# Reordering the Vector engine's work in the attention stage: norm statistics, scans and the running maximum are split and interleaved

A Trainium2 kernel in raw Bass, reviewed for correctness before it was run.

## The reference

~~~python
import numpy as np
import jax
import jax.numpy as jnp
def _softmax(x, axis=-1):
    return jax.nn.softmax(x, axis=axis)
def _gelu(x):
    return jax.nn.gelu(x, approximate=True)
def _silu(x):
    return jax.nn.silu(x)
def _sigmoid(x):
    return jax.nn.sigmoid(x)
def _layernorm(x, axis=-1, eps=1e-05):
    m = jnp.mean(x, axis=axis, keepdims=True)
    v = jnp.var(x, axis=axis, keepdims=True)
    return (x - m) / jnp.sqrt(v + eps)
def _scatter_add(tgt, idx, src, axis=0):
    return tgt.at[idx].add(src)
def _segment_sum(src, seg, n):
    return jax.ops.segment_sum(src, seg, n)
kernel_name = 'mk_lm_tower_d1_tok_ids1024_r4_715298'
def setup_inputs(seed: int=0):
    np.random.seed(seed)
    _w = jnp.asarray
    def _rec_inputs():
        import jax
        import jax.numpy as jnp
        _rk = jax.random.key(seed)
        x = jax.random.randint(jax.random.fold_in(_rk, 1), (16, 1024), 0, 15000, jnp.int32)
        fside_BS_expr_values = 4.61189 + 3.33308 * jax.random.normal(jax.random.fold_in(_rk, 21), (16, 1024), jnp.float32)
        return (x, fside_BS_expr_values)
    x, fside_BS_expr_values = _rec_inputs()
    def _L0_tok_setup():
        import jax, jax.numpy as jnp
        import numpy as np
        B, S, H, HID, V, NSPEC = (8, 1024, 256, 128, 15000, 5)
        EPS = 1e-12
        SLOPE = 0.01
        def _leaky(x):
            return jnp.where(x >= 0, x, SLOPE * x)
        key = jax.random.key(seed)
        ks = jax.random.split(key, 12)
        gene_ids = jax.random.randint(ks[0], (B, S), 0, V)
        cont = jax.random.uniform(ks[1], (B, S), jnp.float32, 0.0, 10.0)
        spec_mask = jax.random.uniform(ks[2], (B, S)) < 0.05
        spec_vals = -jax.random.randint(ks[3], (B, S), 1, NSPEC + 1).astype(jnp.float32)
        expr_values = jnp.where(spec_mask, spec_vals, cont)
        gene_emb = jax.random.normal(ks[4], (V, H), jnp.float32) * 0.02
        W1 = jax.random.normal(ks[5], (HID,), jnp.float32) * 0.5
        b1 = jax.random.normal(ks[6], (HID,), jnp.float32) * 0.1
        W2 = jax.random.normal(ks[7], (HID, H), jnp.float32) * 0.05
        b2 = jax.random.normal(ks[8], (H,), jnp.float32) * 0.1
        special_emb = jax.random.normal(ks[9], (NSPEC, HID), jnp.float32) * 0.02
        special_emb = special_emb.at[2].set(0.0)
        pos_emb = jax.random.normal(ks[10], (S, H), jnp.float32) * 0.02
        gamma = jnp.ones((H,), jnp.float32)
        beta = jnp.zeros((H,), jnp.float32)
        return dict(gene_ids=gene_ids, expr_values=expr_values, gene_emb=gene_emb, W1=W1, b1=b1, W2=W2, b2=b2, special_emb=special_emb, pos_emb=pos_emb, gamma=gamma, beta=beta)
    _L0_tok_all = _L0_tok_setup()
    _L0_tok_in = {k: v for k, v in _L0_tok_all.items() if k in ('gene_emb', 'W1', 'b1', 'W2', 'b2', 'special_emb', 'pos_emb', 'gamma', 'beta')}
    del _L0_tok_all
    def _L0_attn_setup():
        import jax, jax.numpy as jnp
        import numpy as np
        TWO_PI = 6.283185307179586
        key = jax.random.key(seed)
        k1, k2, k3, k4, k5, k6 = jax.random.split(key, 6)
        B, T, D = (2, 2048, 256)
        x = jax.random.normal(k1, (B, T, D), dtype=jnp.float32)
        s = 1.0 / np.sqrt(D)
        Wk = jax.random.uniform(k2, (D, D), jnp.float32, -s, s)
        Wv = jax.random.uniform(k3, (D, D), jnp.float32, -s, s)
        Wo = jax.random.uniform(k4, (D, D), jnp.float32, -s, s)
        freqs = jax.random.uniform(k5, (D,), jnp.float32, 0.0, TWO_PI)
        return {'x': x, 'Wk': Wk, 'Wv': Wv, 'Wo': Wo, 'freqs': freqs}
    _L0_attn_all = _L0_attn_setup()
    _L0_attn_in = {k: v for k, v in _L0_attn_all.items() if k in ('Wk', 'Wv', 'Wo', 'freqs')}
    del _L0_attn_all
    def _L0_ffn_setup():
        import jax, jax.numpy as jnp
        import numpy as np
        BLOCK = 32
        W_BITS = 4
        ACT_BITS = 16
        def act_qdq(x):
            qmax = 2.0 ** (ACT_BITS - 1) - 1.0
            scale = jnp.maximum(jnp.max(jnp.abs(x)) / qmax, 1e-12)
            return jnp.clip(jnp.round(x / scale), -qmax - 1.0, qmax) * scale
        def fixed_qdq_u16(x):
            scale = 1.0 / 65536.0
            return jnp.clip(jnp.round(x / scale), 0.0, 65535.0) * scale
        def lpbq_dequant(w):
            O, I = w.shape
            qmax = 2.0 ** (W_BITS - 1) - 1.0
            wb = w.reshape(O, I // BLOCK, BLOCK)
            s = jnp.maximum(jnp.max(jnp.abs(wb), axis=-1, keepdims=True) / qmax, 1e-12)
            wq = jnp.clip(jnp.round(wb / s), -qmax - 1.0, qmax) * s
            return wq.reshape(O, I)
        key = jax.random.key(seed)
        k1, k2, k3, k4 = jax.random.split(key, 4)
        B, S, H, I = (2, 1024, 256, 768)
        x = jax.random.normal(k1, (B, S, H), jnp.float32)
        w_gate = jax.random.normal(k2, (I, H), jnp.float32) * 0.02
        w_up = jax.random.normal(k3, (I, H), jnp.float32) * 0.02
        w_down = jax.random.normal(k4, (H, I), jnp.float32) * 0.02
        return {'x': x, 'w_gate': w_gate, 'w_up': w_up, 'w_down': w_down}
    _L0_ffn_all = _L0_ffn_setup()
    _L0_ffn_in = {k: v for k, v in _L0_ffn_all.items() if k in ('w_gate', 'w_up', 'w_down')}
    del _L0_ffn_all
    return {'x': x, 'fside_BS_expr_values': fside_BS_expr_values, 'L0_tok_gene_emb': _L0_tok_in['gene_emb'], 'L0_tok_W1': _L0_tok_in['W1'], 'L0_tok_b1': _L0_tok_in['b1'], 'L0_tok_W2': _L0_tok_in['W2'], 'L0_tok_b2': _L0_tok_in['b2'], 'L0_tok_special_emb': _L0_tok_in['special_emb'], 'L0_tok_pos_emb': _L0_tok_in['pos_emb'], 'L0_tok_gamma': _L0_tok_in['gamma'], 'L0_tok_beta': _L0_tok_in['beta'], 'L0_attn_Wk': _L0_attn_in['Wk'], 'L0_attn_Wv': _L0_attn_in['Wv'], 'L0_attn_Wo': _L0_attn_in['Wo'], 'L0_attn_freqs': _L0_attn_in['freqs'], 'L0_ffn_w_gate': _L0_ffn_in['w_gate'], 'L0_ffn_w_up': _L0_ffn_in['w_up'], 'L0_ffn_w_down': _L0_ffn_in['w_down']}
def reference(x, fside_BS_expr_values, L0_tok_gene_emb, L0_tok_W1, L0_tok_b1, L0_tok_W2, L0_tok_b2, L0_tok_special_emb, L0_tok_pos_emb, L0_tok_gamma, L0_tok_beta, L0_attn_Wk, L0_attn_Wv, L0_attn_Wo, L0_attn_freqs, L0_ffn_w_gate, L0_ffn_w_up, L0_ffn_w_down):
    import jax
    import jax.numpy as jnp
    def _L0_tok_ref(gene_ids, expr_values, gene_emb, W1, b1, W2, b2, special_emb, pos_emb, gamma, beta):
        import jax, jax.numpy as jnp
        import numpy as np
        B, S, H, HID, V, NSPEC = (8, 1024, 256, 128, 15000, 5)
        EPS = 1e-12
        SLOPE = 0.01
        def _leaky(x):
            return jnp.where(x >= 0, x, SLOPE * x)
        x = expr_values
        special = x < 0
        mapped = jnp.clip(-(x.astype(jnp.int32) + 1), 0, NSPEC - 1)
        spec_e = special_emb[mapped]
        cont_e = _leaky(x[..., None] * W1 + b1)
        h = jnp.where(special[..., None], spec_e, cont_e)
        expr_e = _leaky(h) @ W2 + b2
        emb = gene_emb[gene_ids] + expr_e + pos_emb[None, :, :]
        mu = jnp.mean(emb, axis=-1, keepdims=True)
        var = jnp.mean(jnp.square(emb - mu), axis=-1, keepdims=True)
        out = (emb - mu) * jax.lax.rsqrt(var + EPS) * gamma + beta
        return out
    def _L0_attn_ref(x, Wk, Wv, Wo, freqs):
        import jax, jax.numpy as jnp
        import numpy as np
        TWO_PI = 6.283185307179586
        B, T, C = x.shape
        k_real = x @ Wk.T
        v_real = x @ Wv.T
        v = v_real.astype(jnp.complex64)
        t = jnp.arange(T, dtype=jnp.float32)
        rotors = jnp.exp(1j * (t[:, None] * freqs[None, :])).astype(jnp.complex64)
        memory_trace = jnp.cumsum(v * rotors[None, :, :], axis=1)
        retrieved = jnp.real(memory_trace * jnp.conj(rotors)[None, :, :])
        return retrieved @ Wo.T
    def _L0_ffn_ref(x, w_gate, w_up, w_down):
        import jax, jax.numpy as jnp
        import numpy as np
        BLOCK = 32
        W_BITS = 4
        ACT_BITS = 16
        def act_qdq(x):
            qmax = 2.0 ** (ACT_BITS - 1) - 1.0
            scale = jnp.maximum(jnp.max(jnp.abs(x)) / qmax, 1e-12)
            return jnp.clip(jnp.round(x / scale), -qmax - 1.0, qmax) * scale
        def fixed_qdq_u16(x):
            scale = 1.0 / 65536.0
            return jnp.clip(jnp.round(x / scale), 0.0, 65535.0) * scale
        def lpbq_dequant(w):
            O, I = w.shape
            qmax = 2.0 ** (W_BITS - 1) - 1.0
            wb = w.reshape(O, I // BLOCK, BLOCK)
            s = jnp.maximum(jnp.max(jnp.abs(wb), axis=-1, keepdims=True) / qmax, 1e-12)
            wq = jnp.clip(jnp.round(wb / s), -qmax - 1.0, qmax) * s
            return wq.reshape(O, I)
        x = act_qdq(x)
        up = act_qdq(x @ lpbq_dequant(w_up).T)
        gate = act_qdq(x @ lpbq_dequant(w_gate).T)
        sig = fixed_qdq_u16(jax.nn.sigmoid(gate))
        gate = act_qdq(gate * sig)
        o = act_qdq(gate * up)
        return o @ lpbq_dequant(w_down).T
    h = _L0_tok_ref(x, fside_BS_expr_values, L0_tok_gene_emb, L0_tok_W1, L0_tok_b1, L0_tok_W2, L0_tok_b2, L0_tok_special_emb, L0_tok_pos_emb, L0_tok_gamma, L0_tok_beta)
    h = h + _L0_attn_ref(_layernorm(h, axis=-1), L0_attn_Wk, L0_attn_Wv, L0_attn_Wo, L0_attn_freqs)
    h = h + _L0_ffn_ref(_layernorm(h, axis=-1), L0_ffn_w_gate, L0_ffn_w_up, L0_ffn_w_down)
    return h
_drawn_inputs = setup_inputs
def setup_inputs(seed=0):
    import zlib
    import numpy as np
    out = dict(_drawn_inputs(seed))
    spreads = {'L0_tok_gamma': (1.0, 0.2), 'L0_tok_beta': (0.0, 0.1)}
    factors = {'L0_tok_special_emb': 4.471,
     'L0_ffn_w_gate': 8.0,
     'L0_ffn_w_up': 8.0,
     'L0_ffn_w_down': 8.0}
    for name, (base, spread) in spreads.items():
        noise = np.random.default_rng([zlib.crc32(name.encode()), seed]).standard_normal(out[name].shape)
        drawn = base * np.exp(spread * noise) if base else spread * noise
        out[name] = jnp.asarray(drawn.astype(out[name].dtype))
    for name, factor in factors.items():
        out[name] = (out[name] * factor).astype(out[name].dtype)
    return out
~~~

## The kernel before

This version passed the check below.

Parts that the change does not touch are left out, as marked.

~~~python
from contextlib import ExitStack
import numpy as np
import concourse.bass as bass
from concourse import mybir
ACT = mybir.ActivationFunctionType
ALU = mybir.AluOpType
AX_X = mybir.AxisListType.X
F32, F16, BF16 = mybir.dt.float32, mybir.dt.float16, mybir.dt.bfloat16
I32, I16, U16 = mybir.dt.int32, mybir.dt.int16, mybir.dt.uint16
RMAX = bass.bass_isa.ReduceOp.max
P = 128
B, T, H, HID, INNER = 16, 1024, 256, 128, 768
NSPEC = 5
N = B * T
CH = 512
TPC = CH // P
NC = N // CH
KH = H // P
KI = INNER // P
PAIR = 2
UNITS = KI // PAIR
UW = PAIR * CH
BLOCK = 32
NB = KH * KI * P // BLOCK
WW = KH * KI * P
PARTS = 3
VROWS = PARTS * PARTS + PARTS
EROWS = PARTS * NSPEC
QMAX = 32767.0
SLOPE = 0.01
MAGIC = 12582912.0
WTOP = 16384.0
TWO_PI = 2 * np.pi
PI_A = 6.28125
PI_B = float(np.floor((TWO_PI - PI_A) * 2**20) / 2**20)
PI_C = float(np.float32(TWO_PI - PI_A - PI_B))
PI_LOW = 3.1415925
class Chunk:
    def __init__(self, c, half, s2, s4):
        self.c, self.half, self.s2, self.s4 = c, half, s2, s4
class Resident:
    pass
class Scratch:
    def __init__(self, nc):
        def tensor(name, shape, dt=F32):
            return nc.dram_tensor(name, shape, dt, kind="Internal").ap()
# ... lines 47 to 81 left out
def prepare(nc, io, w, dram):
    with ExitStack() as ctx:
        def sb(name, shape, dt):
            return ctx.enter_context(nc.sbuf_tensor(name, shape, dt))
        def sem(name):
            return ctx.enter_context(nc.semaphore(name))
# ... lines 88 to 116 left out
        psG = ctx.enter_context(nc.psum_tensor("psG", [P, 512], F32))
        psX = [ctx.enter_context(nc.psum_tensor(f"psX{i}", [P, 2048], F16)) for i in range(2)]
# ... lines 119 to 126 left out
        def _(dve):
# ... lines 128 to 183 left out
            for m in range(3):
# ... lines 185 to 200 left out
                link(dve.reciprocal(wfac[:, :], wpow[:, :]))
                link(dve.tensor_scalar(wfac[:, :], wfac[:, :], WTOP, None, ALU.mult))
                link(dve.tensor_scalar(w.unscale[:, m:m + 1], wpow[:, :], 1.0 / WTOP, None, ALU.mult))
                flat = wq[:, :, :].rearrange("p b i -> p (b i)")
                link(dve.tensor_scalar(flat, flat, wfac[:, 0:1], None, ALU.mult))
                link(dve.tensor_copy(whalf[m][:, 0, :], flat))
                link(dve.tensor_tensor(whalf[m][:, 1, :], flat, whalf[m][:, 0, :], ALU.subtract), f"w{m}")
        @block.sync
        def _(sp):
            sp.dma_start(expr[:, :], io["expr"]).then_inc(expr_in, 16)
            for dst, src in ((wrow[:, :], io["w1_rows"]), (spec[:, :], io["special_t"]), (w.w2[:, :], io["w2"]),
                             (freq[:, :], io["freqs"]), (b2[:, :], io["b2"]), (w.gamma[:, :], io["gamma"]),
                             (w.beta[:, :], io["beta"]), (w.wv[:, :, :], io["wv_t"]), (w.wo[:, :, :], io["wo_t"])):
                sp.dma_start(dst, src).then_inc(small_in, 16)
            sp.dma_start(w.pos[:, :, :], io["pos"]).then_inc(table_in, 16)
            sp.dma_start(wnat[0][:, :, :], io["w_gate"]).then_inc(wnat_in, 16)
# ... lines 217 to 219 left out
            for r in range(VROWS):
                src = xpart[:, r // PARTS, :] if r < PARTS * PARTS else keep[:, :]
                sp.dma_start(dram.rows[r].rearrange("(p f) -> p f", p=P), src).then_inc(rows_out, 16)
            for r in range(PARTS):
                sp.dma_start(dram.rows[VROWS + r * NSPEC:VROWS + (r + 1) * NSPEC].rearrange("s (p f) -> p s f", p=P),
# ... lines 225 to 245 left out
        def _(act):
            act.wait_ge(dve_step, mark["angles"])
            act.activation(w.sin[:, :, :], angle[:, :, :], ACT.Sin).then_inc(sin_done, 1)
            act.activation(w.cos[:, :, :], turns[:, :, :], ACT.Sin, scale=-1.0,
                           bias=w.eps[:, 2:3]).then_inc(sin_done, 1)
            for m in range(3):
                for part in range(2):
                    n = 2 * m + part
                    act.wait_ge(turned, n + 1)
                    act.activation(w.ffn[m][:, part, :], psX[n % 2][:, 0:WW], ACT.Copy).then_inc(copied, 1)
        @block.tensor
        def _(pe):
            pe.wait_ge(dve_step, mark["leaky"])
            pe.matmul(psG[0:NSPEC, 0:H], leaky[:, :], w.w2[:, :], start=True, stop=True).then_inc(spec_done, 1)
            pe.wait_ge(ident_ready, 2)
            for m in range(3):
                outs, ins = (KI, KH) if m < 2 else (KH, KI)
                pe.wait_ge(dve_step, mark[f"w{m}"])
                for part in range(2):
                    n = 2 * m + part
                    if n >= 2:
                        pe.wait_ge(copied, n - 1)
                    for o in range(outs):
                        for i in range(ins):
                            src = (o * ins + i) * P
                            dst = (i * outs + o) * P
                            mm = pe.transpose(psX[n % 2][:, dst:dst + P], whalf[m][:, part, src:src + P],
                                              ident16[:, :])
                    mm.then_inc(turned, 1)
def attend(nc, io, w, dram):
    with ExitStack() as ctx:
        def sb(name, shape, dt=F32):
            return ctx.enter_context(nc.sbuf_tensor(name, shape, dt))
        def psum(name, cols):
            return ctx.enter_context(nc.psum_tensor(name, [P, cols], F32))
        def sem(name):
            return ctx.enter_context(nc.semaphore(name))
        ids = sb("ids", [P, 2, TPC], I32)
        vrows = sb("vrows", [P, 2, CH], BF16)
        erows = sb("erows", [P, 2, CH], BF16)
        gene = sb("gene", [P, 2, TPC, H])
        pre = sb("pre", [P, 2, CH])
        hid = sb("hid", [P, 2, CH])
        h0 = sb("h0", [P, 4, TPC, H])
        x1 = sb("x1", [P, TPC, H])
        x1t = sb("x1t", [P, KH, CH])
        spun = sb("spun", [P, 2, KH, CH])
        memory = sb("memory", [P, 2, 2, KH, CH])
        back_re = sb("back_re", [P, KH, CH])
        back_im = sb("back_im", [P, KH, CH])
        read = sb("read", [P, 2, KH, CH])
        h1 = sb("h1", [P, 2, TPC, H])
        x2 = sb("x2", [P, TPC, H])
        x2t = sb("x2t", [P, 2, KH, CH])
        chunk_max = sb("chunk_max", [P, 1])
        ps_pre, ps_turn = psum("ps_pre", CH), psum("ps_turn", CH)
        ps_emb, ps_out, ps_v = psum("ps_emb", TPC * H), psum("ps_out", TPC * H), psum("ps_v", KH * CH)
        ln_emb, ln_attn, ln_ffn = (Norm(name, sb, sem) for name in ("ln_emb", "ln_attn", "ln_ffn"))
        rows_in = [sem(f"rows_in{i}") for i in range(2)]
        gathered = [sem(f"gathered{i}") for i in range(2)]
        h1_stored = [sem(f"h1_stored{i}") for i in range(2)]
        x2_stored = [sem(f"x2_stored{i}") for i in range(2)]
        pad_zero, pool_turn, gene_pos = sem("pad_zero"), sem("pool_turn"), sem("gene_pos")
        dve_turn, pre_out = sem("dve_turn"), sem("pre_out")
        pre_done, hid_done, emb_done, sum_done = sem("pre_done"), sem("hid_done"), sem("emb_done"), sem("sum_done")
        gamma_done, h0_done = sem("gamma_done"), sem("h0_done")
        x1_turned, x1t_done, v_done = sem("x1_turned"), sem("x1t_done"), sem("v_done")
        spun_done, scan_done = sem("spun_done"), sem("scan_done")
        re_done, im_done, read_done = sem("re_done"), sem("im_done"), sem("read_done")
        out_done, h1_done = sem("out_done"), sem("h1_done")
        x2_turned, x2t_done, max_done, largest_done = sem("x2_turned"), sem("x2t_done"), sem("max_done"), sem("largest_done")
        OFFSETS = (0, 1, 2, 3, 4, 5, 6)
        UNROLL, FIRST, LAST = 4, 2, NC // 4
        block = ctx.enter_context(nc.Block())
        @block.sync
        def _(sp):
            sp.wait_ge(pad_zero, 2)
            def step(g, a, s, b, c, d, e):
                if g:
                    wait(sp, emb_done, g.c - 1)
                    wait(sp, gathered[g.s2], 16 * TPC * g.half)
                    sp.dma_start(ids[:, g.s2, :], io["ids"][g.c]).then_inc(rows_in[g.s2], 16)
                    sp.dma_start(vrows[0:VROWS, g.s2, :], dram.rows[0:VROWS, bass.ds(g.c * CH, CH)])\
                      .then_inc(rows_in[g.s2], 16)
                    sp.dma_start(erows[0:EROWS, g.s2, :], dram.rows[VROWS:VROWS + EROWS, bass.ds(g.c * CH, CH)])\
                      .then_inc(rows_in[g.s2], 16)
                if d:
                    sp.wait_ge(h1_done, d.c + 1)
                    sp.dma_start(dram.h1[d.c], h1[:, d.s2, :, :]).then_inc(h1_stored[d.s2], 16)
                    sp.wait_ge(x2t_done, KH * (d.c + 1))
                    sp.dma_start(dram.x2t[d.c], x2t[:, d.s2, :, :]).then_inc(x2_stored[d.s2], 16)
            run_steps(sp, step, OFFSETS, UNROLL, FIRST, LAST)
            for i in range(2):
                sp.wait_ge(h1_stored[i], 16 * NC // 2)
                sp.wait_ge(x2_stored[i], 16 * NC // 2)
        @block.gpsimd
        def _(pool):
            pool.memset(vrows[:, :, :], 0.0).then_inc(pad_zero, 1)
            pool.memset(erows[:, :, :], 0.0).then_inc(pad_zero, 1)
            def step(g, a, s, b, c, d, e):
                if a:
                    pool.wait_ge(gathered[a.s2], 16 * TPC * (a.half + 1))
                    pool.tensor_tensor(gene[:, a.s2, :, :], gene[:, a.s2, :, :],
                                       w.pos[:, TPC * a.s2:TPC * (a.s2 + 1), :], ALU.add).then_inc(gene_pos, 1)
                if g:
                    wait(pool, rows_in[g.s2], 16 * 3 * (g.half + 1))
                    wait(pool, sum_done, g.c - 1)
                    pool.sem_inc(pool_turn, 1)
                    for i in range(TPC):
                        pool.indirect_dma_start(gene[:, g.s2, i, :], None, io["gene_emb"],
                                                bass.IndirectOffsetOnAxis(ap=ids[:, g.s2, i:i + 1], axis=0))\
                            .then_inc(gathered[g.s2], 16)
                if s:
                    pool.wait_ge(gamma_done, s.c + 1)
                    pool.tensor_tensor(h0[:, s.s4, :, :], h0[:, s.s4, :, :],
                                       w.beta[:, :].unsqueeze(1).to_broadcast([P, TPC, H]), ALU.add)\
                        .then_inc(h0_done, 1)
                if c:
                    pool.wait_ge(scan_done, 4 * (c.c + 1))
                    wait(pool, read_done, c.c)
                    pool.tensor_tensor(back_im[:, :, :], memory[:, c.s2, 1, :, :],
                                       w.sin[:, :, CH * c.s2:CH * (c.s2 + 1)], ALU.mult).then_inc(im_done, 1)
                if c:
                    pool.wait_ge(re_done, c.c + 1)
                    pool.wait_ge(im_done, c.c + 1)
                    wait(pool, out_done, c.c - 1)
                    pool.tensor_tensor(read[:, c.s2, :, :], back_re[:, :, :], back_im[:, :, :], ALU.add)\
                        .then_inc(read_done, 1)
            run_steps(pool, step, OFFSETS, UNROLL, FIRST, LAST)
        @block.scalar
        def _(act):
            def deviation(ln, x, eps):
                act.wait_ge(ln.mv_done, TPC * (x.c + 1))
                wait(act, ln.inv_done, x.c)
                act.activation(ln.sd[:, :], ln.mv[:, :, 1], ACT.Sqrt, bias=w.eps[:, eps:eps + 1])\
                   .then_inc(ln.sd_done, 1)
            def normalise(ln, x, dst, src):
                act.wait_ge(ln.shift_done, x.c + 1)
                for i in range(TPC):
                    act.activation(dst[:, i, :], src[:, i, :], ACT.Identity, bias=ln.shift[:, i:i + 1],
                                   scale=ln.inv[:, i:i + 1]).then_inc(ln.out_done, 1)
            def step(g, a, s, b, c, d, e):
                if b:
                    deviation(ln_attn, b, 1)
                    wait(act, x1_turned, KH * b.c)
                    normalise(ln_attn, b, x1, h0[:, b.s4, :, :])
                    wait(act, v_done, b.c)
                    for h in range(KH):
                        act.wait_ge(x1_turned, KH * b.c + h + 1)
                        act.activation(x1t[:, h, :], ps_turn[:, :], ACT.Copy).then_inc(x1t_done, 1)
                if g:
                    act.wait_ge(pre_done, g.c + 1)
                    wait(act, hid_done, g.c - 1)
                    act.activation(pre[:, g.s2, :], ps_pre[:, :], ACT.Copy).then_inc(pre_out, 1)
                if d:
                    deviation(ln_ffn, d, 1)
                if a:
                    deviation(ln_emb, a, 0)
                if d:
                    wait(act, x2_turned, KH * d.c)
                    normalise(ln_ffn, d, x2, h1[:, d.s2, :, :])
                if a:
                    normalise(ln_emb, a, h0[:, a.s4, :, :], h0[:, a.s4, :, :])
                if d:
                    wait(act, x2_stored[d.s2], 16 * d.half)
                    wait(act, max_done, d.c - 1)
                    for h in range(KH):
                        act.wait_ge(x2_turned, KH * d.c + h + 1)
                        act.activation(x2t[:, d.s2, h, :], ps_turn[:, :], ACT.Copy).then_inc(x2t_done, 1)
            run_steps(act, step, OFFSETS, UNROLL, FIRST, LAST)
        @block.tensor
        def _(pe):
            def turn(src, ln, x, h, done):
                pe.wait_ge(ln.out_done, TPC * (x.c + 1))
                for i in range(TPC):
                    mm = pe.transpose(ps_turn[:, i * P:(i + 1) * P], src[:, i, h * P:(h + 1) * P], w.ident[:, :])
                mm.then_inc(done, 1)
            def step(g, a, s, b, c, d, e):
# ... lines 424 to 429 left out
                                           w.wo[:, h, :], start=(h == 0), stop=(h == KH - 1))
                    mm.then_inc(out_done, 1)
                if a:
                    pe.wait_ge(hid_done, a.c + 1)
                    wait(pe, sum_done, a.c)
                    for i in range(TPC):
                        pe.matmul(ps_emb[:, i * H:(i + 1) * H], hid[:, a.s2, i * P:(i + 1) * P], w.w2[:, :],
                                  start=True, stop=False)
                        mm = pe.matmul(ps_emb[:, i * H:(i + 1) * H], erows[:, a.s2, i * P:(i + 1) * P],
                                       w.erow[:, :], start=False, stop=True)
                    mm.then_inc(emb_done, 1)
                if g:
                    pe.wait_ge(rows_in[g.s2], 16 * 3 * (g.half + 1))
                    wait(pe, pre_out, g.c)
                    pe.matmul(ps_pre[:, :], w.vrow[:, :], vrows[:, g.s2, :], start=True, stop=True)\
                      .then_inc(pre_done, 1)
                if b:
                    for h in range(KH):
                        wait(pe, x2t_done, KH * (b.c - 2))
                        wait(pe, x1t_done, KH * b.c + h)
                        turn(x1, ln_attn, b, h, x1_turned)
                    pe.wait_ge(x1t_done, KH * (b.c + 1))
                    wait(pe, spun_done, 2 * b.c)
                    for o in range(KH):
                        for h in range(KH):
                            mm = pe.matmul(ps_v[:, o * CH:(o + 1) * CH], w.wv[:, h, o * P:(o + 1) * P], x1t[:, h, :],
                                           start=(h == 0), stop=(h == KH - 1))
                    mm.then_inc(v_done, 1)
                if d:
                    wait(pe, x1t_done, min(KH * (d.c + 3), KH * NC) if isinstance(d.c, int) else KH * (d.c + 3))
                    for h in range(KH):
                        wait(pe, x2t_done, KH * d.c + h)
                        turn(x2, ln_ffn, d, h, x2_turned)
            run_steps(pe, step, OFFSETS, UNROLL, FIRST, LAST)
        @block.vector
        def _(dve):
            def moments(ln, x, src):
                for i in range(TPC):
                    dve.bn_stats(ln.stats[:, i, :], src[:, i, :]).then_inc(ln.stats_done, 1)
                wait(dve, ln.sd_done, x.c)
                dve.wait_ge(ln.stats_done, TPC * (x.c + 1))
                dve.sem_inc(dve_turn, 1)
                for i in range(TPC):
                    dve.bn_aggr(ln.mv[:, i, :], ln.stats[:, i, :]).then_inc(ln.mv_done, 1)
            def inverse(ln, x):
                dve.wait_ge(ln.sd_done, x.c + 1)
                wait(dve, ln.out_done, TPC * x.c)
                dve.reciprocal(ln.inv[:, :], ln.sd[:, :]).then_inc(ln.inv_done, 1)
                dve.wait_ge(ln.inv_done, x.c + 1)
                dve.scalar_tensor_tensor(out=ln.shift[:, :], in0=ln.mv[:, :, 0], scalar=-1.0, in1=ln.inv[:, :],
                                         op0=ALU.mult, op1=ALU.mult).then_inc(ln.shift_done, 1)
            def step(g, a, s, b, c, d, e):
                if c:
                    dve.wait_ge(v_done, c.c + 1)
                    wait(dve, scan_done, 4 * c.c)
                    for part, table in enumerate((w.cos, w.sin)):
                        dve.tensor_tensor(spun[:, part, :, :], ps_v[:, :].rearrange("p (h t) -> p h t", h=KH),
                                          table[:, :, CH * c.s2:CH * (c.s2 + 1)], ALU.mult).then_inc(spun_done, 1)
                if e:
                    dve.wait_ge(x2t_done, KH * (e.c + 1))
                    dve.tensor_reduce(chunk_max[:, :], x2t[:, e.s2, :, :].rearrange("p h t -> p (h t)"), AX_X, ALU.max,
                                      apply_absolute_value=True).then_inc(max_done, 1)
                    dve.wait_ge(max_done, e.c + 1)
                    dve.tensor_tensor(w.largest[:, 0:1], w.largest[:, 0:1], chunk_max[:, :], ALU.max)\
                       .then_inc(largest_done, 1)
                    dve.wait_ge(largest_done, e.c + 1)
                if s:
                    dve.wait_ge(ln_emb.out_done, TPC * (s.c + 1))
                    dve.tensor_tensor(h0[:, s.s4, :, :], h0[:, s.s4, :, :],
                                      w.gamma[:, :].unsqueeze(1).to_broadcast([P, TPC, H]), ALU.mult)\
                       .then_inc(gamma_done, 1)
                if b:
                    dve.wait_ge(h0_done, b.c + 1)
                    moments(ln_attn, b, h0[:, b.s4, :, :])
                if b:
                    inverse(ln_attn, b)
                if c:
                    dve.wait_ge(spun_done, 2 * (c.c + 1))
                    wait(dve, im_done, c.c - 1)
                    for part in (1, 0):
                        for h in range(KH):
                            start = memory[:, 0, part, h, CH - 1:CH] if c.s2 else 0.0
                            dve.tensor_tensor_scan(memory[:, c.s2, part, h, :], w.ones[:, :], spun[:, part, h, :],
                                                   start, ALU.mult, ALU.add).then_inc(scan_done, 1)
                if d:
                    dve.wait_ge(out_done, d.c + 1)
                    wait(dve, h1_stored[d.s2], 16 * d.half)
                    dve.tensor_tensor(h1[:, d.s2, :, :], ps_out[:, :].rearrange("p (i h) -> p i h", h=H),
                                      h0[:, d.s4, :, :], ALU.add).then_inc(h1_done, 1)
                    dve.wait_ge(h1_done, d.c + 1)
                    moments(ln_ffn, d, h1[:, d.s2, :, :])
                if a:
                    dve.wait_ge(emb_done, a.c + 1)
                    dve.wait_ge(gene_pos, a.c + 1)
                    dve.tensor_tensor(h0[:, a.s4, :, :], ps_emb[:, :].rearrange("p (i h) -> p i h", h=H),
                                      gene[:, a.s2, :, :], ALU.add).then_inc(sum_done, 1)
                if d:
                    inverse(ln_ffn, d)
                if a:
                    dve.wait_ge(sum_done, a.c + 1)
                    moments(ln_emb, a, h0[:, a.s4, :, :])
                if c:
                    dve.wait_ge(scan_done, 4 * (c.c + 1))
                    wait(dve, read_done, c.c)
                    dve.tensor_tensor(back_re[:, :, :], memory[:, c.s2, 0, :, :],
                                      w.cos[:, :, CH * c.s2:CH * (c.s2 + 1)], ALU.mult).then_inc(re_done, 1)
                if a:
                    inverse(ln_emb, a)
                if g:
                    dve.wait_ge(pre_out, g.c + 1)
                    wait(dve, emb_done, g.c - 1)
                    dve.scalar_tensor_tensor(out=hid[:, g.s2, :], in0=pre[:, g.s2, :], scalar=SLOPE * SLOPE,
                                             in1=pre[:, g.s2, :], op0=ALU.mult, op1=ALU.max).then_inc(hid_done, 1)
            run_steps(dve, step, OFFSETS, UNROLL, FIRST, LAST)
def scales(nc, w, name, column, to_real, outs):
    scale, inverse, products = outs
    with ExitStack() as ctx:
        def sem(what):
            return ctx.enter_context(nc.semaphore(f"{name}_{what}"))
        every = ctx.enter_context(nc.sbuf_tensor(f"{name}_every", [P, 1], F32))
        reduced, dve_step = sem("reduced"), sem("step")
        block = ctx.enter_context(nc.Block())
        f = w.factor
        @block.gpsimd
        def _(pool):
            pool.partition_all_reduce(every[:, :], w.largest[:, column:column + 1], P, RMAX).then_inc(reduced, 1)
        @block.vector
        def _(dve):
            count = [0]
            def link(ins):
                count[0] += 1
                ins.then_inc(dve_step, 1)
                dve.wait_ge(dve_step, count[0])
            dve.wait_ge(reduced, 1)
            if to_real is not None:
                link(dve.tensor_tensor(every[:, :], every[:, :], f[:, to_real:to_real + 1], ALU.mult))
            link(dve.tensor_scalar(f[:, scale:scale + 1], every[:, :], 1.0 / QMAX, 1e-12, ALU.mult, ALU.max))
            link(dve.reciprocal(f[:, inverse:inverse + 1], f[:, scale:scale + 1]))
            if to_real is not None:
                link(dve.tensor_tensor(f[:, inverse:inverse + 1], f[:, inverse:inverse + 1],
                                       f[:, to_real:to_real + 1], ALU.mult))
            for dst, a, b in products:
                link(dve.tensor_tensor(f[:, dst:dst + 1], a, b, ALU.mult))
X_SCALE, X_INV = 0, 1
G_REAL, G_SCALE, G_INV = 2, 3, 4
U_REAL, U_SCALE, U_INV = 5, 6, 7
A_REAL, A_SCALE, A_INV = 8, 9, 10
O_REAL, O_SCALE, O_INV = 11, 12, 13
D_REAL = 14
NFACTOR = 15
def split_products(pe, ps, weights, xhi, xlo, c, unit, gate_col):
    for i in range(PAIR):
        o = (PAIR * unit + i) * P
        for h in range(KH):
            hi, lo = (x[:, bass.ds(c * (KH * CH) + h * CH, CH)] for x in (xhi, xlo))
            wa, wb = (weights[:, part, h * INNER + o:h * INNER + o + P] for part in range(2))
            pe.matmul(ps[:, i * CH:(i + 1) * CH], wa, hi, start=(h == 0), stop=False)
            pe.matmul(ps[:, i * CH:(i + 1) * CH], wa, lo, start=False, stop=False)
            mm = pe.matmul(ps[:, i * CH:(i + 1) * CH], wb, hi, start=False, stop=(h == KH - 1))
    return mm
def gate_up(nc, w, dram, xhi, xlo):
    with ExitStack() as ctx:
        def sb(name, shape, dt=F32):
            return ctx.enter_context(nc.sbuf_tensor(name, shape, dt))
        def sem(name):
            return ctx.enter_context(nc.semaphore(name))
# ... lines 596 to 599 left out
        ps = [ctx.enter_context(nc.psum_tensor(f"gu_ps{i}", [P, UW], F32)) for i in range(UNITS)]
# ... lines 601 to 603 left out
        mm_done, gate_max, up_out, up_max = sem("gu_mm_done"), sem("gate_max"), sem("up_out"), sem("up_max")
        largest_done = sem("gu_largest_done")
        OFFSETS, UNROLL, FIRST, LAST = (0, 1), 2, 2, NC // 2
        block = ctx.enter_context(nc.Block())
        @block.sync
        def _(sp):
            def step(q, m):
                if q:
                    wait(sp, int_done, q.c - 1)
                    sp.dma_start(xin[:, q.s2, :], dram.x2t[q.c]).then_inc(x_in[q.s2], 16)
                if m:
                    for u in range(UNITS):
# ... lines 616 to 648 left out
        def _(dve):
            def step(q, m):
                if q:
                    where = bass.ds(q.c * (KH * CH), KH * CH)
                    dve.wait_ge(int_done, q.c + 1)
                    dve.tensor_scalar(xhi[:, where], xint[:, q.s2, :], 1.0, None, ALU.mult).then_inc(hi_done, 1)
                    dve.wait_ge(hi_done, q.c + 1)
                    dve.tensor_tensor(xlo[:, where], xint[:, q.s2, :], xhi[:, where], ALU.subtract)\
                       .then_inc(lo_done, 1)
                if m:
                    wait(dve, largest_done, 2 * m.c)
                    for u in range(UNITS):
                        dve.wait_ge(mm_done, 2 * UNITS * m.c + u + 1)
                        dve.tensor_reduce(unit_max[:, u:u + 1], ps[u][:, :], AX_X, ALU.max,
                                          apply_absolute_value=True).then_inc(gate_max, 1)
                    for u in range(UNITS):
                        dve.wait_ge(up_out, UNITS * m.c + u + 1)
                        dve.tensor_reduce(unit_max[:, UNITS + u:UNITS + u + 1], up[:, u, :], AX_X, ALU.max,
                                          apply_absolute_value=True).then_inc(up_max, 1)
                    dve.wait_ge(gate_max, UNITS * (m.c + 1))
                    dve.wait_ge(up_max, UNITS * (m.c + 1))
                    for n in range(2):
                        dve.wait_ge(largest_done, 2 * m.c + n) if not isinstance(m.c, int) or m.c + n else None
                        dve.tensor_reduce(w.recent[:, n:n + 1], unit_max[:, UNITS * n:UNITS * (n + 1)], AX_X, ALU.max)\
                           .then_inc(largest_done, 1)
                    dve.wait_ge(largest_done, 2 * m.c + 2)
                    dve.tensor_tensor(w.largest[:, 1:3], w.largest[:, 1:3], w.recent[:, 0:2], ALU.max)\
                       .then_inc(w.kept, 1)
                    dve.wait_ge(w.kept, m.c + 1)
            run_steps(dve, step, OFFSETS, UNROLL, FIRST, LAST)
def gated_max(nc, w, dram, xhi, xlo):
    with ExitStack() as ctx:
        def sb(name, shape, dt=F32):
            return ctx.enter_context(nc.sbuf_tensor(name, shape, dt))
        def sem(name):
            return ctx.enter_context(nc.semaphore(name))
# ... lines 685 to 689 left out
        ps = [ctx.enter_context(nc.psum_tensor(f"gm_ps{i}", [P, UW], F32)) for i in range(UNITS)]
# ... lines 691 to 693 left out
        OFFSETS, UNROLL, FIRST, LAST = (0,), 2, 1, NC // 2
# ... lines 695 to 715 left out
        def _(dve):
            def step(m):
                for u in range(UNITS):
# ... lines 719 to 721 left out
                    dve.wait_ge(sigq_done, UNITS * m.c + u + 1)
                    dve.tensor_tensor(gated[:, u, :], gate[:, u, :], sigq[:, u, :], ALU.mult).then_inc(gated_done, 1)
                    dve.wait_ge(gated_done, UNITS * m.c + u + 1)
                    dve.tensor_reduce(unit_max[:, u:u + 1], gated[:, u, :], AX_X, ALU.max,
                                      apply_absolute_value=True).then_inc(unit_done, 1)
                dve.wait_ge(unit_done, UNITS * (m.c + 1))
                dve.tensor_reduce(w.recent[:, 0:1], unit_max[:, :], AX_X, ALU.max).then_inc(largest_done, 1)
                dve.wait_ge(largest_done, 2 * m.c + 1)
                dve.tensor_tensor(w.largest[:, 3:4], w.largest[:, 3:4], w.recent[:, 0:1], ALU.max)\
                   .then_inc(largest_done, 1)
                dve.wait_ge(largest_done, 2 * m.c + 2)
            run_steps(dve, step, OFFSETS, UNROLL, FIRST, LAST)
def hidden(nc, w, dram, xhi, xlo):
    with ExitStack() as ctx:
        def sb(name, shape, dt=F32):
            return ctx.enter_context(nc.sbuf_tensor(name, shape, dt))
        def sem(name):
            return ctx.enter_context(nc.semaphore(name))
# ... lines 740 to 747 left out
        ps = [ctx.enter_context(nc.psum_tensor(f"hd_ps{i}", [P, UW], F32)) for i in range(UNITS)]
# ... lines 749 to 753 left out
        OFFSETS, UNROLL, FIRST, LAST = (0,), 2, 1, NC // 2
# ... lines 755 to 797 left out
        def _(dve):
            def step(m):
                for u in range(UNITS):
# ... lines 801 to 804 left out
                    dve.scalar_tensor_tensor(out=gated[:, u, :], in0=sigq[:, u, :], scalar=w.factor[:, A_INV:A_INV + 1],
                                             in1=gate[:, u, :], op0=ALU.mult, op1=ALU.mult).then_inc(gated_done, 1)
                    dve.wait_ge(gated_done, UNITS * m.c + u + 1)
                    dve.wait_ge(upq_done, UNITS * m.c + u + 1)
                    wait(dve, stored[u], 16 * m.c)
                    dve.tensor_tensor(prod[:, u, :], gated[:, u, :], upq[:, u, :], ALU.mult).then_inc(prod_done, 1)
                    dve.wait_ge(prod_done, UNITS * m.c + u + 1)
                    dve.tensor_reduce(unit_max[:, u:u + 1], prod[:, u, :], AX_X, ALU.max,
                                      apply_absolute_value=True).then_inc(unit_done, 1)
                dve.wait_ge(unit_done, UNITS * (m.c + 1))
                dve.tensor_reduce(w.recent[:, 0:1], unit_max[:, :], AX_X, ALU.max).then_inc(largest_done, 1)
                dve.wait_ge(largest_done, 2 * m.c + 1)
                dve.tensor_tensor(w.largest[:, 4:5], w.largest[:, 4:5], w.recent[:, 0:1], ALU.max)\
                   .then_inc(largest_done, 1)
                dve.wait_ge(largest_done, 2 * m.c + 2)
            run_steps(dve, step, OFFSETS, UNROLL, FIRST, LAST)
def down(nc, w, dram, out):
    with ExitStack() as ctx:
        def sb(name, shape, dt=F32):
            return ctx.enter_context(nc.sbuf_tensor(name, shape, dt))
        def sem(name):
            return ctx.enter_context(nc.semaphore(name))
# ... lines 827 to 831 left out
        ps = [ctx.enter_context(nc.psum_tensor(f"dn_ps{i}", [P, TPC * H], F32)) for i in range(2)]
# ... lines 833 to 836 left out
        OFFSETS, UNROLL, FIRST, LAST = (0, 1), 2, 2, NC // 2
        block = ctx.enter_context(nc.Block())
        @block.sync
        def _(sp):
            def step(q, m):
                if q:
# ... lines 843 to 845 left out
                    wait(sp, out_stored[q.s2], 16 * q.half)
                    sp.dma_start(res[:, q.s2, :], dram.h1[q.c]).then_inc(res_in[q.s2], 16)
            run_steps(sp, step, OFFSETS, UNROLL, FIRST, LAST)
        @block.scalar
# ... lines 850 to 880 left out
        def _(dve):
            def step(q, m):
# ... lines 883 to 889 left out
                if m:
                    dve.wait_ge(mm_done, m.c + 1)
                    dve.wait_ge(res_in[m.s2], 16 * (m.half + 1))
                    dve.scalar_tensor_tensor(out=res[:, m.s2, :], in0=ps[m.s2][:, :], scalar=w.factor[:, D_REAL:D_REAL + 1],
                                             in1=res[:, m.s2, :], op0=ALU.mult, op1=ALU.add).then_inc(res_done, 1)
            run_steps(dve, step, OFFSETS, UNROLL, FIRST, LAST)
def tower(nc, io, out):
    dram = Scratch(nc)
    with ExitStack() as ctx:
        def sb(stack, name, shape, dt=F32):
            return stack.enter_context(nc.sbuf_tensor(name, shape, dt))
# ... lines 901 to 906 left out
        w.kept = ctx.enter_context(nc.semaphore("kept"))
        w.pool_turn = ctx.enter_context(nc.semaphore("hd_pool_turn"))
# ... lines 909 to 936 left out
def scales_gated(nc, w):
    with ExitStack() as ctx:
        done = ctx.enter_context(nc.semaphore("a_real_done"))
        with nc.Block() as block:
            @block.vector
            def _(dve):
                dve.tensor_scalar(w.factor[:, A_REAL:A_REAL + 1], w.factor[:, G_SCALE:G_SCALE + 1], 1.0 / 65536.0,
                                  None, ALU.mult).then_inc(done, 1)
                dve.wait_ge(done, 1)
    f = w.factor
    scales(nc, w, "sa", 3, A_REAL, (A_SCALE, A_INV, [
        (O_REAL, f[:, A_SCALE:A_SCALE + 1], f[:, U_SCALE:U_SCALE + 1])]))
def kernel(x, fside_BS_expr_values, L0_tok_gene_emb, L0_tok_W1, L0_tok_b1, L0_tok_W2, L0_tok_b2, L0_tok_special_emb,
# ... lines 950 to 981 left out
    io = {name: nc.dram_tensor(f"in_{name}", a.shape, mybir.dt.from_np(a.dtype), kind="ExternalInput").ap()
          for name, a in arrays.items()}
    out = nc.dram_tensor("out", (N, H), F32, kind="ExternalOutput").ap()
# ... lines 985 to 988 left out
~~~

## The change

The change breaks the Vector engine's per-chunk norm sequence into statistics, aggregate, inverse and shift, and spreads these pieces among the scans, the residual add, the embedding sum and the hidden activation. Each short dependent operation then has other Vector work between it and its producer, which for the inverse, the shift and the maximum's update helps to cover the semaphore round trips to itself and to the Scalar engine. The sine half of the rotation and its scan go first, and the running absolute maximum moves to the end of the step. The filler `dve_turn` increment is dropped, because the waits for the aggregates now sit in front of a neighbouring `tensor_tensor`.

~~~diff
--- before.py
+++ after.py
@@ -305,9 +305,9 @@
         gathered = [sem(f"gathered{i}") for i in range(2)]
         h1_stored = [sem(f"h1_stored{i}") for i in range(2)]
         x2_stored = [sem(f"x2_stored{i}") for i in range(2)]
         pad_zero, pool_turn, gene_pos = sem("pad_zero"), sem("pool_turn"), sem("gene_pos")
-        dve_turn, pre_out = sem("dve_turn"), sem("pre_out")
+        pre_out = sem("pre_out")
         pre_done, hid_done, emb_done, sum_done = sem("pre_done"), sem("hid_done"), sem("emb_done"), sem("sum_done")
         gamma_done, h0_done = sem("gamma_done"), sem("h0_done")
         x1_turned, x1t_done, v_done = sem("x1_turned"), sem("x1t_done"), sem("v_done")
         spun_done, scan_done = sem("spun_done"), sem("scan_done")
@@ -462,85 +462,115 @@
                         turn(x2, ln_ffn, d, h, x2_turned)
             run_steps(pe, step, OFFSETS, UNROLL, FIRST, LAST)
         @block.vector
         def _(dve):
-            def moments(ln, x, src):
+            def statistics(ln, x, src):
                 for i in range(TPC):
                     dve.bn_stats(ln.stats[:, i, :], src[:, i, :]).then_inc(ln.stats_done, 1)
+            def statistics_ready(ln, x):
                 wait(dve, ln.sd_done, x.c)
                 dve.wait_ge(ln.stats_done, TPC * (x.c + 1))
-                dve.sem_inc(dve_turn, 1)
+            def aggregate(ln, x):
                 for i in range(TPC):
                     dve.bn_aggr(ln.mv[:, i, :], ln.stats[:, i, :]).then_inc(ln.mv_done, 1)
             def inverse(ln, x):
                 dve.wait_ge(ln.sd_done, x.c + 1)
                 wait(dve, ln.out_done, TPC * x.c)
                 dve.reciprocal(ln.inv[:, :], ln.sd[:, :]).then_inc(ln.inv_done, 1)
+            def shift(ln, x):
                 dve.wait_ge(ln.inv_done, x.c + 1)
                 dve.scalar_tensor_tensor(out=ln.shift[:, :], in0=ln.mv[:, :, 0], scalar=-1.0, in1=ln.inv[:, :],
                                          op0=ALU.mult, op1=ALU.mult).then_inc(ln.shift_done, 1)
+            def scan(c, part):
+                for h in range(KH):
+                    start = memory[:, 0, part, h, CH - 1:CH] if c.s2 else 0.0
+                    dve.tensor_tensor_scan(memory[:, c.s2, part, h, :], w.ones[:, :], spun[:, part, h, :],
+                                           start, ALU.mult, ALU.add).then_inc(scan_done, 1)
             def step(g, a, s, b, c, d, e):
                 if c:
                     dve.wait_ge(v_done, c.c + 1)
                     wait(dve, scan_done, 4 * c.c)
-                    for part, table in enumerate((w.cos, w.sin)):
+                    for part, table in ((1, w.sin), (0, w.cos)):
                         dve.tensor_tensor(spun[:, part, :, :], ps_v[:, :].rearrange("p (h t) -> p h t", h=KH),
                                           table[:, :, CH * c.s2:CH * (c.s2 + 1)], ALU.mult).then_inc(spun_done, 1)
-                if e:
-                    dve.wait_ge(x2t_done, KH * (e.c + 1))
-                    dve.tensor_reduce(chunk_max[:, :], x2t[:, e.s2, :, :].rearrange("p h t -> p (h t)"), AX_X, ALU.max,
-                                      apply_absolute_value=True).then_inc(max_done, 1)
-                    dve.wait_ge(max_done, e.c + 1)
-                    dve.tensor_tensor(w.largest[:, 0:1], w.largest[:, 0:1], chunk_max[:, :], ALU.max)\
-                       .then_inc(largest_done, 1)
-                    dve.wait_ge(largest_done, e.c + 1)
+                if b:
+                    dve.wait_ge(h0_done, b.c + 1)
+                    statistics(ln_attn, b, h0[:, b.s4, :, :])
                 if s:
                     dve.wait_ge(ln_emb.out_done, TPC * (s.c + 1))
+                    if b:
+                        statistics_ready(ln_attn, b)
                     dve.tensor_tensor(h0[:, s.s4, :, :], h0[:, s.s4, :, :],
                                       w.gamma[:, :].unsqueeze(1).to_broadcast([P, TPC, H]), ALU.mult)\
                        .then_inc(gamma_done, 1)
+                elif b:
+                    statistics_ready(ln_attn, b)
                 if b:
-                    dve.wait_ge(h0_done, b.c + 1)
-                    moments(ln_attn, b, h0[:, b.s4, :, :])
-                if b:
-                    inverse(ln_attn, b)
+                    aggregate(ln_attn, b)
                 if c:
                     dve.wait_ge(spun_done, 2 * (c.c + 1))
                     wait(dve, im_done, c.c - 1)
-                    for part in (1, 0):
-                        for h in range(KH):
-                            start = memory[:, 0, part, h, CH - 1:CH] if c.s2 else 0.0
-                            dve.tensor_tensor_scan(memory[:, c.s2, part, h, :], w.ones[:, :], spun[:, part, h, :],
-                                                   start, ALU.mult, ALU.add).then_inc(scan_done, 1)
+                    scan(c, 1)
+                if b:
+                    inverse(ln_attn, b)
                 if d:
                     dve.wait_ge(out_done, d.c + 1)
                     wait(dve, h1_stored[d.s2], 16 * d.half)
                     dve.tensor_tensor(h1[:, d.s2, :, :], ps_out[:, :].rearrange("p (i h) -> p i h", h=H),
                                       h0[:, d.s4, :, :], ALU.add).then_inc(h1_done, 1)
+                if b:
+                    shift(ln_attn, b)
+                if c:
+                    scan(c, 0)
+                if d:
                     dve.wait_ge(h1_done, d.c + 1)
-                    moments(ln_ffn, d, h1[:, d.s2, :, :])
+                    statistics(ln_ffn, d, h1[:, d.s2, :, :])
                 if a:
                     dve.wait_ge(emb_done, a.c + 1)
                     dve.wait_ge(gene_pos, a.c + 1)
+                    if d:
+                        statistics_ready(ln_ffn, d)
                     dve.tensor_tensor(h0[:, a.s4, :, :], ps_emb[:, :].rearrange("p (i h) -> p i h", h=H),
                                       gene[:, a.s2, :, :], ALU.add).then_inc(sum_done, 1)
+                elif d:
+                    statistics_ready(ln_ffn, d)
                 if d:
-                    inverse(ln_ffn, d)
+                    aggregate(ln_ffn, d)
                 if a:
                     dve.wait_ge(sum_done, a.c + 1)
-                    moments(ln_emb, a, h0[:, a.s4, :, :])
+                    statistics(ln_emb, a, h0[:, a.s4, :, :])
                 if c:
                     dve.wait_ge(scan_done, 4 * (c.c + 1))
                     wait(dve, read_done, c.c)
+                    if a:
+                        statistics_ready(ln_emb, a)
                     dve.tensor_tensor(back_re[:, :, :], memory[:, c.s2, 0, :, :],
                                       w.cos[:, :, CH * c.s2:CH * (c.s2 + 1)], ALU.mult).then_inc(re_done, 1)
+                elif a:
+                    statistics_ready(ln_emb, a)
                 if a:
-                    inverse(ln_emb, a)
+                    aggregate(ln_emb, a)
+                if d:
+                    inverse(ln_ffn, d)
                 if g:
                     dve.wait_ge(pre_out, g.c + 1)
                     wait(dve, emb_done, g.c - 1)
                     dve.scalar_tensor_tensor(out=hid[:, g.s2, :], in0=pre[:, g.s2, :], scalar=SLOPE * SLOPE,
                                              in1=pre[:, g.s2, :], op0=ALU.mult, op1=ALU.max).then_inc(hid_done, 1)
+                if d:
+                    shift(ln_ffn, d)
+                if a:
+                    inverse(ln_emb, a)
+                if e:
+                    dve.wait_ge(x2t_done, KH * (e.c + 1))
+                    dve.tensor_reduce(chunk_max[:, :], x2t[:, e.s2, :, :].rearrange("p h t -> p (h t)"), AX_X, ALU.max,
+                                      apply_absolute_value=True).then_inc(max_done, 1)
+                if a:
+                    shift(ln_emb, a)
+                if e:
+                    dve.wait_ge(max_done, e.c + 1)
+                    dve.tensor_tensor(w.largest[:, 0:1], w.largest[:, 0:1], chunk_max[:, :], ALU.max)\
+                       .then_inc(largest_done, 1)
             run_steps(dve, step, OFFSETS, UNROLL, FIRST, LAST)
 def scales(nc, w, name, column, to_real, outs):
     scale, inverse, products = outs
     with ExitStack() as ctx:
~~~

## The check

The check is the build for the chip, then a run in the instruction-level simulator with its race detector on. The run must end, and the outputs must be finite and agree with the reference within bounds. The ways it can end:

A. it passes
B. a data race: two accesses to the same memory (SBUF, PSUM or DRAM) that nothing orders, a PSUM bank conflict among them
C. a semaphore race: a wait that different increments can meet, or an increment or clear that is not ordered with a wait and can change what the wait sees
D. deadlock or hang: instructions wait on each other for ever, whether the build finds the cycle, the simulator stops, or the run times out
E. NaN or inf turns up in an output or on the way
F. wrong values: finite, but they differ from the reference by more than the check allows
G. a read of memory that was never written or still holds another tile's data, or an access out of bounds
H. the build refuses the kernel: no space, an operand or instruction that the hardware rules do not allow, or a check of the builder such as low-precision accumulation
I. the chip stops the program with an error

## The review, before the run

Notation: in step t, g handles chunk t, a t-1, s t-2, b t-3, c t-4, d t-5 and e t-6. NC is 32, so the last steps run without the early stages, and t=37 holds only e.

**Deadlock.** The new Vector order was walked against the other engines.
- `inverse(ln_attn, b)` needs `sd_done`, which needs only the `aggregate` issued earlier in the step.
- `inverse(ln_ffn, d)` needs the Scalar engine to pass the attention normalise, the x1t copies and the `pre` copy. Those need `shift(ln_attn, b)`, the spun products and PE's work on a, g and b, and all the Vector parts are issued earlier.
- `inverse(ln_emb, a)` needs `deviation(ln_emb, a, 0)`, which the Scalar engine runs before it waits for the FFN shift.
- The late maximum needs x2t of chunk t-6, copied in step t-1. The Scalar engine's `wait(act, max_done, d.c - 1)` in step t needs the maximum of chunk t-7, issued in step t-1. No cycle.
- `statistics(ln_attn)` ahead of gamma needs only the previous step's `h0_done`.

**Counts.**
- Scans still give 4 increments per chunk, as 2 + 2, and `back_re` and Pool wait for `4 * (c.c + 1)`.
- `spun_done` stays at 2 per chunk. Swapping sine and cosine changes nothing, because the scan waits for both.
- Every present b, d or a reaches `statistics_ready` exactly once, through the nested `if` or the `elif`.

**Buffers.**
- `ln.stats`: the previous `inverse` waited for `sd_done`, which follows every aggregate of that chunk. Safe.
- `ln.mv` against the previous chunk's `shift`: attention is ordered through `v_done` and embedding through `ln_emb.out_done`. FFN is ordered through `out_done`, provided PE's partly hidden output block belongs to d, as its place in the step implies. Safe.
- `ln.inv` and `ln.shift`: `wait(dve, ln.out_done, TPC * x.c)` is kept. Safe.
- `h0`: a and d share a slot, since t-1 and t-5 agree modulo 4. `dve.wait_ge(h1_done, d.c + 1)` still stands between the residual add and the new sum. Safe.
- `memory`: `im_done`, and `read_done` from the previous step, protect both halves. The carry is protected by `scan_done` at `4 * c.c`. Safe.
- `x2t`: the Scalar engine overwrites a slot only after `max_done` for chunk d-2. Safe.
- PSUM: `ps_v`, `ps_out` and `ps_emb` still have one Vector reader each, and the PE handshakes shown are unchanged.

**Least trust: the running maximum.** The old block ended with `dve.wait_ge(largest_done, e.c + 1)`. The new one does not, and no visible line waits on `largest_done` any more. `chunk_max` and `w.largest` therefore have no direct guard from one chunk to the next.

In a full step many later Vector completions are waited for before the next maximum, for example `spun_done` and `stats_done`. A FIFO engine finishes the old update before those. The `max_done` wait likewise covers the read of `w.largest`.

The thin case is t=36 to t=37. The update for chunk 30 reads `chunk_max`, and the next Vector instruction is the `tensor_reduce` for chunk 31, which overwrites it. The `x2t_done` wait between them descends from a shift issued before that update. Only in-order execution protects this write-after-read. The Trainium skill's page on VectorE reports stale data for a same-engine read-after-write, and its PSUM page describes ScalarE/VectorE queues as strict FIFO. A detector that demands a semaphore for this pair would report a race. The last update of `w.largest` likewise relies on the end of the Block before Pool's all-reduce reads it.

**Build.** In steady state a `tensor_tensor` now takes four waits instead of `sem_inc` separating the waits from `bn_aggr`. In the ramp steps `bn_aggr` follows its waits directly, with Python integer values. Small risk.

**Numerics.** The same arithmetic runs on the same operands, and the maximum is order-free. No shape or index changes.

The missing maximum guard is a real weakening. The remaining accesses keep an order under in-order Vector execution, which narrowly favours a pass.

Chances: A 0.50, B 0.34, C 0.04, D 0.04, E 0.01, F 0.01, G 0.01, H 0.04, I 0.01.

Forecast: A

## The result

The version failed with a data race.

~~~text
RaceCondition: Single-core race (core 0)
WRITE(chunk_max) without proper synchronization with prior op READ(chunk_max) which is DVE instruction #1473, but this WRITE is only synchronized with DVE instructions through #1472.
Prior Instruction I-3268 : DVE TensorTensor wait:S[max_done]>=31 out=[dt.float32@largest_set:[[5, 128], [1, 1]]] in=[dt.float32@largest_set:[[5, 128], [1, 1]], dt.float32@chunk_max_set:[[1, 128], [1, 1]]] op=AluOpType.max  update:S[largest_done]++1
Current Instruction I-3270 : DVE TensorReduce wait:S[x2t_done]>=64 out=[dt.float32@chunk_max_set:[[1, 128], [1, 1]]] in=[dt.float32@x2t_set+1024:[[2048, 128], [1, 1024]]] op=AluOpType.max axis=AxisListType.X apply_absolute_value=True  update:S[max_done]++1
~~~

## The repair

A later version passed the same check. Against the failing version:

~~~diff
--- before.py
+++ after.py
@@ -555,18 +555,19 @@
                     dve.wait_ge(pre_out, g.c + 1)
                     wait(dve, emb_done, g.c - 1)
                     dve.scalar_tensor_tensor(out=hid[:, g.s2, :], in0=pre[:, g.s2, :], scalar=SLOPE * SLOPE,
                                              in1=pre[:, g.s2, :], op0=ALU.mult, op1=ALU.max).then_inc(hid_done, 1)
                 if d:
                     shift(ln_ffn, d)
                 if a:
                     inverse(ln_emb, a)
                 if e:
+                    wait(dve, largest_done, e.c)
                     dve.wait_ge(x2t_done, KH * (e.c + 1))
                     dve.tensor_reduce(chunk_max[:, :], x2t[:, e.s2, :, :].rearrange("p h t -> p (h t)"), AX_X, ALU.max,
                                       apply_absolute_value=True).then_inc(max_done, 1)
                 if a:
                     shift(ln_emb, a)
                 if e:
                     dve.wait_ge(max_done, e.c + 1)
                     dve.tensor_tensor(w.largest[:, 0:1], w.largest[:, 0:1], chunk_max[:, :], ALU.max)\
                        .then_inc(largest_done, 1)
~~~

## Why

**The fault.** `chunk_max` is one `[P, 1]` buffer that is used again for every chunk. The `tensor_reduce` writes it, and the `tensor_tensor` that updates `w.largest[:, 0:1]` reads it. Before the change, `dve.wait_ge(largest_done, e.c + 1)` followed that update, so the next write of `chunk_max` came only after the read had completed. The change moved the reduce and the update to the end of the step and dropped that wait. The update still increments `largest_done`, but no line of the stage shown in the change waits on it.

**The trips.** Stage e handles chunk t-6 in step t.
- The prior instruction waits for `max_done` at 31. That is `e.c + 1` with `e.c` = 30, so t = 36.
- The current one waits for `x2t_done` at 64. That is `KH * (e.c + 1)` with KH = 2 and `e.c` = 31, so t = 37. Its input offset of 1024 is `KH * CH`, slot 1, which fits an odd chunk.

In step 36 only d (chunk 31) and e (chunk 30) are present. The Vector engine ends that step with `shift(ln_ffn, d)`, the reduce for chunk 30, and the update. Step 37 holds only e, so the next Vector instruction is the reduce for chunk 31.

**What orders the two.** Two waits of the Vector engine matter.
- `dve.wait_ge(max_done, e.c + 1)` in step 36 proves that the reduce of chunk 30 is complete. By code order that is the Vector instruction just before the update. This matches a message that puts the update at #1473 and the known order at "through #1472".
- The `x2t_done` wait traces back through the Scalar copies, PE transposes and normalise to `shift_done`. That increment comes from a shift issued before the reduce of chunk 30, so it says nothing about the update.

Nothing therefore records that the read in #1473 is finished when the next reduce writes.

**Why this pair.** In a step that still has d, lines such as `dve.wait_ge(h1_done, d.c + 1)` come between one update and the next reduce. They wait for a Vector instruction issued after the old update, which also covers that update if completion on one engine is in order. The message's wording "through #1472" fits such accounting. Step 37 has no such line.

**The repair.** It adds one line, `wait(dve, largest_done, e.c)`, before the reduce. Each chunk adds 1 to `largest_done`, so at `e.c` = 31 the wait asks for 31, and the 31st increment is the update for chunk 30. This is a real order between the read and the write, not a way of hiding the pair. It cannot block for ever, since the update is earlier on the same engine and its own waits can be met. Because it stands before the next write, other work in a full step can still run between the update and the wait.

The split norm functions, the sine-first order, the nested `if`/`elif` waits and the removal of `dve_turn` have nothing to do with the fault. The repair leaves them all alone, and that version passed.

**Not settled.** The run shows the first report only. The pass with this single line shows that no other guard was needed to pass this check. No run shows whether a guard in step 37 alone, or the old wait put back after the update, would also have passed (not run).

## On a chip

Harm on a chip is unlikely, but no run shows it: the Trainium skill's PSUM page calls the VectorE queue strict FIFO, and the reduce streams 1024 elements per partition before its single result, while the earlier update reads one. The skill's VectorE page reports stale data between two of its instructions for a same-engine read-after-write and gives no such measurement for a write-after-read, so nothing shown establishes harm for this pair; it rests on those pages and the code.

## The review in hindsight

The review named the cause, the missing guard on `chunk_max`, and even the pair: chunk 30's update in t=36 against chunk 31's reduce in t=37. It then chose A.

The step that went wrong is "The remaining accesses keep an order under in-order Vector execution, which narrowly favours a pass." It leaned, with nothing shown to support it, towards a race detector that takes issue order on one engine as synchronisation. Under the running maximum it had said "Only in-order execution protects this write-after-read." and that a detector that demands a semaphore for the pair would report a race.

The code argued against that assumption. The kernel that passed guarded this same kind of reuse with a semaphore: the old `dve.wait_ge(largest_done, e.c + 1)`, and in `gated_max` the closing `dve.wait_ge(largest_done, 2 * m.c + 2)`, which stands between the read of `w.recent` and its next write. `dve.wait_ge(w.kept, m.c + 1)` in `gate_up` likewise stands between the read of `w.recent` there and its next write. Since a race detector is part of the check, the pair that it had found without such a wait should have decided for B.

Its account of full steps, where later waits cover the old update, fits the message well.

## What to carry to other kernels

When a wait is moved or dropped, list each read that it ordered before a later write, same-engine reuse included, and find the line that now does so. Work through the last steps of a software pipeline separately: waits of neighbouring stages that cover a reuse in full steps can vanish there. A semaphore that is incremented but no longer waited on is a cheap sign that a guard may be gone. In this check, issue order on one engine did not count as synchronisation for a write after a read.
